# Opening phase reworked: first batch's normalisation and Gram product pipelined tile by tile, PE warm-up added, first batch's mix and routing schedule moved

A Trainium2 kernel in raw Bass, reviewed for correctness before it was run.

## The reference

~~~python
import numpy as np
import jax
import jax.numpy as jnp
def _softmax(x, axis=-1):
    return jax.nn.softmax(x, axis=axis)
def _gelu(x):
    return jax.nn.gelu(x, approximate=True)
def _silu(x):
    return jax.nn.silu(x)
def _sigmoid(x):
    return jax.nn.sigmoid(x)
def _layernorm(x, axis=-1, eps=1e-05):
    m = jnp.mean(x, axis=axis, keepdims=True)
    v = jnp.var(x, axis=axis, keepdims=True)
    return (x - m) / jnp.sqrt(v + eps)
def _scatter_add(tgt, idx, src, axis=0):
    return tgt.at[idx].add(src)
def _segment_sum(src, seg, n):
    return jax.ops.segment_sum(src, seg, n)
kernel_name = 'mk_sandwich_d1_jaxref_r4_a225a8'
def setup_inputs(seed: int=0):
    np.random.seed(seed)
    _w = jnp.asarray
    def _L0_attn_setup():
        import jax, jax.numpy as jnp
        import numpy as np
        import math
        B, N, D, H = (8, 1024, 256, 16)
        DH = D // H
        key = jax.random.key(seed)
        k1, k2, k3, k4 = jax.random.split(key, 4)
        s = 1.0 / math.sqrt(D)
        return {'x': jax.random.normal(k1, (B, N, D), dtype=jnp.float32), 'Wqk': jax.random.normal(k2, (D, D), dtype=jnp.float32) * s, 'Wv': jax.random.normal(k3, (D, D), dtype=jnp.float32) * s, 'Wo': jax.random.normal(k4, (D, D), dtype=jnp.float32) * s, 'tau': jnp.ones((H, 1, 1), dtype=jnp.float32)}
    _L0_attn_in = _L0_attn_setup()
    def _L0_ffn_setup():
        import jax, jax.numpy as jnp
        import numpy as np
        import math
        D_MODEL = 256
        D_FF = 1024
        NUM_EXPERTS = 8
        NUM_SHARED = 1
        E_ROUTED = NUM_EXPERTS - NUM_SHARED
        TOP_K = 2
        CAP_FACTOR = 1.25
        B, S = (4, 512)
        T = B * S
        CAPACITY = math.ceil(CAP_FACTOR * T * TOP_K / E_ROUTED)
        SHARED_SCALE = 1.0
        def _layernorm(x, g, b, eps=1e-05):
            mu = jnp.mean(x, axis=-1, keepdims=True)
            var = jnp.mean((x - mu) ** 2, axis=-1, keepdims=True)
            return (x - mu) * jax.lax.rsqrt(var + eps) * g + b
        key = jax.random.key(seed)
        ks = jax.random.split(key, 10)
        s = 0.02
        return {'x': jax.random.normal(ks[0], (B, S, D_MODEL), dtype=jnp.float32), 'ln_g': jnp.ones((D_MODEL,), jnp.float32), 'ln_b': jnp.zeros((D_MODEL,), jnp.float32), 'Wr': jax.random.normal(ks[1], (D_MODEL, E_ROUTED), jnp.float32) * s, 'W1': jax.random.normal(ks[2], (E_ROUTED, D_MODEL, D_FF), jnp.float32) * s, 'W3': jax.random.normal(ks[3], (E_ROUTED, D_MODEL, D_FF), jnp.float32) * s, 'W2': jax.random.normal(ks[4], (E_ROUTED, D_FF, D_MODEL), jnp.float32) * s, 'W1s': jax.random.normal(ks[5], (D_MODEL, D_FF), jnp.float32) * s, 'W3s': jax.random.normal(ks[6], (D_MODEL, D_FF), jnp.float32) * s, 'W2s': jax.random.normal(ks[7], (D_FF, D_MODEL), jnp.float32) * s}
    _L0_ffn_in = _L0_ffn_setup()
    _d = {'L0_attn_x': _L0_attn_in['x'], 'L0_attn_Wqk': _L0_attn_in['Wqk'], 'L0_attn_Wv': _L0_attn_in['Wv'], 'L0_attn_Wo': _L0_attn_in['Wo'], 'L0_attn_tau': _L0_attn_in['tau'], 'L0_ffn_ln_g': _L0_ffn_in['ln_g'], 'L0_ffn_ln_b': _L0_ffn_in['ln_b'], 'L0_ffn_Wr': _L0_ffn_in['Wr'], 'L0_ffn_W1': _L0_ffn_in['W1'], 'L0_ffn_W3': _L0_ffn_in['W3'], 'L0_ffn_W2': _L0_ffn_in['W2'], 'L0_ffn_W1s': _L0_ffn_in['W1s'], 'L0_ffn_W3s': _L0_ffn_in['W3s'], 'L0_ffn_W2s': _L0_ffn_in['W2s']}
    _x0 = _d['L0_attn_x']
    _d['L0_attn_x'] = jax.random.normal(jax.random.fold_in(jax.random.key(seed), 1), (4, 2048, 256), dtype=_x0.dtype)
    del _x0
    return _d
def reference(L0_attn_x, L0_attn_Wqk, L0_attn_Wv, L0_attn_Wo, L0_attn_tau, L0_ffn_ln_g, L0_ffn_ln_b, L0_ffn_Wr, L0_ffn_W1, L0_ffn_W3, L0_ffn_W2, L0_ffn_W1s, L0_ffn_W3s, L0_ffn_W2s):
    def _L0_attn_ref(x, Wqk, Wv, Wo, tau):
        import jax, jax.numpy as jnp
        import numpy as np
        import math
        B, N, D, H = (8, 1024, 256, 16)
        DH = D // H
        Bb, Nn, Dd = x.shape
        qk = x @ Wqk
        v = x @ Wv
        qk = jnp.transpose(qk, (0, 2, 1)).reshape(Bb, H, DH, Nn)
        v = jnp.transpose(v, (0, 2, 1)).reshape(Bb, H, DH, Nn)
        dot = jnp.einsum('bhdn,bhen->bhde', qk, qk)
        q2 = jnp.sum(qk * qk, axis=-1)
        logits = 2.0 * dot - q2[..., :, None] - q2[..., None, :]
        logits = logits / jnp.sqrt(jnp.asarray(Nn, dtype=x.dtype))
        logits = logits * tau
        attn = jax.nn.softmax(logits, axis=-1)
        w = jnp.einsum('bhde,bhen->bhdn', attn, v)
        out = jnp.transpose(w.reshape(Bb, Dd, Nn), (0, 2, 1))
        return out @ Wo
    def _L0_ffn_ref(x, ln_g, ln_b, Wr, W1, W3, W2, W1s, W3s, W2s):
        import jax, jax.numpy as jnp
        import numpy as np
        import math
        D_MODEL = 256
        D_FF = 1024
        NUM_EXPERTS = 8
        NUM_SHARED = 1
        E_ROUTED = NUM_EXPERTS - NUM_SHARED
        TOP_K = 2
        CAP_FACTOR = 1.25
        B, S = (4, 512)
        T = B * S
        CAPACITY = math.ceil(CAP_FACTOR * T * TOP_K / E_ROUTED)
        SHARED_SCALE = 1.0
        def _layernorm(x, g, b, eps=1e-05):
            mu = jnp.mean(x, axis=-1, keepdims=True)
            var = jnp.mean((x - mu) ** 2, axis=-1, keepdims=True)
            return (x - mu) * jax.lax.rsqrt(var + eps) * g + b
        Bx, Sx, D = x.shape
        Tn = Bx * Sx
        h = _layernorm(x, ln_g, ln_b).reshape(Tn, D)
        logits = h @ Wr
        top_vals, top_idx = jax.lax.top_k(logits, TOP_K)
        gates = jax.nn.softmax(top_vals, axis=-1)
        idx = top_idx.T.reshape(-1)
        gat = gates.T.reshape(-1)
        tok = jnp.tile(jnp.arange(Tn), TOP_K)
        onehot = jax.nn.one_hot(idx, E_ROUTED, dtype=jnp.int32)
        pos = jnp.sum(jnp.cumsum(onehot, axis=0) * onehot, axis=-1) - 1
        keep = pos < CAPACITY
        pos_c = jnp.where(keep, pos, CAPACITY)
        xe = jnp.zeros((E_ROUTED, CAPACITY, D), h.dtype).at[idx, pos_c].set(h[tok], mode='drop')
        a = jnp.einsum('ecd,edf->ecf', xe, W1)
        b = jnp.einsum('ecd,edf->ecf', xe, W3)
        ye = jnp.einsum('ecf,efd->ecd', jax.nn.silu(a) * b, W2)
        out_slots = ye[jnp.clip(idx, 0, E_ROUTED - 1), jnp.clip(pos_c, 0, CAPACITY - 1)]
        out_slots = out_slots * (gat * keep.astype(gat.dtype))[:, None]
        routed = jnp.zeros((Tn, D), h.dtype).at[tok].add(out_slots)
        shared = jax.nn.silu(h @ W1s) * (h @ W3s) @ W2s
        out = routed + SHARED_SCALE * shared
        return out.reshape(Bx, Sx, D)
    x = L0_attn_x
    x = x + _layernorm(_L0_attn_ref(_layernorm(x, axis=-1), L0_attn_Wqk, L0_attn_Wv, L0_attn_Wo, L0_attn_tau), axis=-1)
    x = x + _layernorm(_L0_ffn_ref(_layernorm(x, axis=-1), L0_ffn_ln_g, L0_ffn_ln_b, L0_ffn_Wr, L0_ffn_W1, L0_ffn_W3, L0_ffn_W2, L0_ffn_W1s, L0_ffn_W3s, L0_ffn_W2s), axis=-1)
    return x
_drawn_inputs = setup_inputs
def setup_inputs(seed=0):
    import zlib
    import numpy as np
    out = dict(_drawn_inputs(seed))
    spreads = {'L0_attn_tau': (1.0, 0.2), 'L0_ffn_ln_g': (1.0, 0.2), 'L0_ffn_ln_b': (0.0, 0.1)}
    factors = {}
    for name, (base, spread) in spreads.items():
        noise = np.random.default_rng([zlib.crc32(name.encode()), seed]).standard_normal(out[name].shape)
        drawn = base * np.exp(spread * noise) if base else spread * noise
        out[name] = jnp.asarray(drawn.astype(out[name].dtype))
    for name, factor in factors.items():
        out[name] = (out[name] * factor).astype(out[name].dtype)
    return out
~~~

## The kernel before

This version passed the check below.

Parts that the change does not touch are left out, as marked.

~~~python
from contextlib import ExitStack
import numpy as np
import concourse.bass as bass
from concourse import mybir
ALU = mybir.AluOpType
ACT = mybir.ActivationFunctionType
AX = mybir.AxisListType
F32 = mybir.dt.float32
F32R = mybir.dt.float32r
BF16 = mybir.dt.bfloat16
I32 = mybir.dt.int32
U32 = mybir.dt.uint32
P = 128
EPS = 1e-5
BIG = 3.0e38
OPEN = 4
TOP_K = 2
NOMINAL_TOKENS = 4 * 512
class Chain:
    def __init__(self, eng, sem, base):
        self.eng, self.sem, self.base, self.n = eng, sem, base, 0
    def step(self, ins):
        self.n += 1
        ins.then_inc(self.sem, 1)
    def settle(self):
        self.eng.wait_ge(self.sem, self.base + self.n)
    def link(self, ins):
        self.step(ins)
        self.settle()
def sandwich_kernel(nc, x_in, Wqk, Wv, Wo, tau, ln_g, ln_b, Wr, W1, W3, W2, W1s, W3s, W2s, x_turned, out):
    B, N, D = x_in.shape
    T = B * N
    H = tau.shape[0]
    DH = D // H
    KC = D // P
    HB = P // DH
    F = W1s.shape[1]
    FM = F // P
    E = Wr.shape[1]
    CAP = -(-int(NOMINAL_TOKENS * TOP_K * 5) // (4 * E))
    GT = 4
    GW = GT * P
    NT = T // P
    NG = T // GW
    GB = N // GW
    TB = N // P
    ST = -(-CAP // P)
    LASTW = CAP - (ST - 1) * P
    HELD = 2
    FIRST = NG - HELD
    HALF = ST // 2
    UW = D + 2
    TOK, GAP = D, D + 1
    SENT = 2 * GT * 16
    ROOM = ST * P
    SPARE = 3
    CLEAR = 4
    SENT_ROWS = 32 * SPARE * P
# ... lines 59 to 62 left out
    x2_d = nc.dram_tensor("x2_scratch", (T, D), F32, kind="Internal").ap()
    sent_d = nc.dram_tensor("sent_scratch", (SENT_ROWS + 2 * GT * 2 * P, UW), F32, kind="Internal").ap()
    sent_t = sent_d[0:SENT_ROWS, :].rearrange("(r p k) w -> p r (k w)", p=P, k=SPARE)
    y_d = nc.dram_tensor("y_scratch", (T + SPARE * P, D), F32, kind="Internal").ap()
    x2_t = x2_d.rearrange("(g t p) d -> g p t d", p=P, t=GT)
    y_t = y_d[0:T, :].rearrange("(g t p) d -> g p t d", p=P, t=GT)
    hT_d = nc.dram_tensor("hT_scratch", (NG, P, KC * GW), F32, kind="Internal").ap()
# ... lines 70 to 73 left out
    NZERO = HELD * GT + SPARE
    y_zero = y_d[FIRST * GW:T + SPARE * P, :].rearrange("(t p) d -> t p d", p=P)
    with ExitStack() as ctx:
        def sb(name, shape, dt=F32):
            return ctx.enter_context(nc.sbuf_tensor("sb_" + name, shape, dt))
        def sem(name):
            return ctx.enter_context(nc.semaphore(name))
        bank = [ctx.enter_context(nc.psum_tensor(f"bank{i}", [P, 512], F32)) for i in range(8)]
# ... lines 82 to 138 left out
        TX, TY = 6, 6
# ... lines 140 to 195 left out
        dve_go = sem("dve_go")
        sp_go = sem("sp_go")
        wv_in = sem("wv_in")
        const_in = sem("const_in")
        vec_in = sem("vec_in")
        tau_in = sem("tau_in")
        const_ok = sem("const_ok")
        tau_ok = sem("tau_ok")
        wvT_ps = sem("wvT_ps")
        wvT_ok = sem("wvT_ok")
        x_in_s = [sem(f"x_in{i}") for i in range(2)]
        a_chain = sem("a_chain")
        a_var = sem("a_var")
        a_rstd = sem("a_rstd")
        xn_ok = sem("xn_ok")
        xhi_ok = sem("xhi_ok")
        xlo_ok = sem("xlo_ok")
        xT_in = [sem(f"xT_in{i}") for i in range(GB)]
        xthi_ok = sem("xthi_ok")
        xtlo_ok = sem("xtlo_ok")
        g_done = sem("g_done")
        m_chain = sem("m_chain")
        m_pe = sem("m_pe")
        m_act = sem("m_act")
        m_dve = sem("m_dve")
        o_ok = sem("o_ok")
        o_half = sem("o_half")
        lno_half = sem("lno_half")
        x2_half = sem("x2_half")
        u_half = sem("u_half")
        first_hi = sem("first_hi")
# ... lines 227 to 292 left out
        NCONST = 21
        H_LOADS = 16 * (GB - 1)
        MA, MP, MD = 6, 6, 5
        PIECES = 6
# ... lines 297 to 331 left out
        def stored(s):
            return sum((n + HELD) % 2 == s for n in range(FIRST))
        NCH = NG + 2 * E
        def piece(j, wset, stage):
            if j < 4:
                return wup_hi[wset][:, j // 2, j % 2, :], wup_lo[wset][:, j // 2, j % 2, :], stage[j % 3]
            m0 = (j - 4) * (FM // 2)
            return (wdn_hi[wset][:, m0:m0 + FM // 2, :], wdn_lo[wset][:, m0:m0 + FM // 2, :],
                    stage[j % 3].rearrange("p (m d) -> p m d", d=D))
        LAST0 = 10
        BESIDE = min((2 * FM * HELD - LAST0) // 2, NG - 1)
        LAST_AT = [LAST0 + 2 * (g * (2 * FM * HELD - LAST0) // (2 * BESIDE)) for g in range(BESIDE)]
        PLACES = 2 * FM * GB
        BEFORE = 56
        END = 2 * FM * FIRST
        schedule = [[] for _ in range(BEFORE + END)]
        def put(b, origin, q, names):
            for name, at in names:
                schedule[BEFORE + origin + at].append((name, b, q))
        X_STEPS = (("x_stats", 0), ("x_norm", 3), ("x_high", 4), ("x_part", 5), ("x_gram", 7))
        T_STEPS = (("x_turned", (13, 16, 18, 20)), ("x_keep", (16, 18, 21, 23)), ("x_low", (17, 19, 22, 24)))
        M_STEPS = ("m_gram", "m_turn", "m_sym", "m_times_wqk", "m_keep_t", "m_dots", "m_keep_s", "m_diag", "m_rowdiag",
                   "m_logits", "m_exp", "m_softmax", "m_times_wo", "m_keep_n", "m_times_wv", "m_high", "m_low")
        X_FIRST_AT = (("x_stats", (8, 9, 11, 13)), ("x_norm", (10, 12, 14, 15)), ("x_gram", (10, 12, 14, 15)),
                      ("x_turned", (14, 14, 14, 15)), ("x_keep", (16, 18, 24, 26)), ("x_low", (19, 20, 34, 34)))
        M_FIRST_AT = (20, 22, 23, 24, 25, 26, 27, 28, 30, 31, 32, 33, 34, 35, 36, 36, 37)
        M_AT_PLACES = (0, 1, 1, 2, 2, 3, 3, 4, 5, 5, 6, 7, 8, 8, 9, 9, 10)
        O_STEPS = (("o_mix", 0), ("o_stats", 1), ("o_norm", 3), ("o_apply", 3), ("o_add", 5), ("u_stats", 7),
                   ("u_norm", 9), ("u_turn0", 11), ("u_turn1", 12), ("u_route", 14), ("u_copy", 15))
        O_NAMES = [name for name, _ in O_STEPS]
        R_NAMES = ("r_top", "r_next", "u_count", "u_slot", "u_place")
        def put_routing(b, origin, pairs, firsts):
            for pair in range(2):
                put(b, origin, pair, zip(R_NAMES, pairs[pair]))
            for q in range(GB):
                put(b, origin, q, [(f"u_send{t}", firsts[q] + t) for t in range(GT)])
        for name, places in X_FIRST_AT:
            for q, at in enumerate(places):
                put(0, -BEFORE, q, [(name, at)])
        put(0, -BEFORE, 0, zip(M_STEPS, M_FIRST_AT))
        put(0, -BEFORE, 0, [("scale_taus", 25)])
        for j, at in enumerate((17, 19, 19, 29, 33, 34)):
            put(0, -BEFORE, j, [("w_first", at)])
        for j, at in enumerate((19, 24, 24, 34, 38, 38)):
            put(0, -BEFORE, j, [("w_first_low", at)])
        for j, at in ((3, 21), (4, 22), (5, 23)):
            put(0, -BEFORE, j, [("w_load", at)])
        for k, at in enumerate((21, 23, 24, 31, 42, 46, 50, 54)):
            put(0, -BEFORE, k, [("clear", at)])
        put(0, -BEFORE, 0, [("silu_ready", 38)])
        for q, places in enumerate(((-14, -13, -12, -12, -11, -10, -8, -7, -6, 1, 2),
                                    (-13, -4, -3, -3, -1, 0, 2, 4, 5, 7, 8),
                                    (-9, 0, 2, 2, 4, 6, 8, 9, 10, 12, 13),
                                    (5, 7, 9, 9, 11, 12, 14, 15, 16, 18, 19))):
            put(0, 0, q, zip(O_NAMES, places))
        put(0, 0, 0, [("h_first", -5)])
        put_routing(0, 0, ((8, 8, 11, 11, 12), (21, 23, 26, 27, 28)), (13, 17, 33, 37))
        X_AT, MIX_AT = (None, 14, 72, 131), (None, 46, 105, 164)
        for b in range(1, B):
            put(b, X_AT[b] - 8 if b > 1 else 0, 0, [("x_first", 0)])
            for q in range(GB):
                put(b, X_AT[b] + 4 * q, q, X_STEPS)
                put(b, X_AT[b], q, [(name, places[q]) for name, places in T_STEPS])
            put(b, MIX_AT[b] - 12, 0, zip(M_STEPS, M_AT_PLACES))
            for q in range(GB):
                put(b, MIX_AT[b] + 5 * q, q, O_STEPS)
            if b < B - 1:
                put_routing(b, MIX_AT[b], ((21, 21, 23, 24, 25), (32, 34, 38, 39, 40)), (27, 31, 46, 50))
            else:
                put_routing(b, MIX_AT[b], ((21, 21, 23, 24, 25), (31, 31, 33, 33, 34)), (26, 30, 35, 39))
        for j in range(PIECES):
            put(B - 1, 0, j, [("w_next", 157 if j < 3 else 181 + 2 * j), ("w_high", 182 + 2 * j), ("w_low", 184 + 2 * j)])
        put(B - 1, 0, 0, [("indices", 200)])
        def o_bank(b, q):
            return 2 if isinstance(b, int) and b == 0 and q == 1 else 4
        WEIGHTS_AT = (1, 3, 5, 7, 9, 11)
        LOW_BEHIND = 2
        def opens(b, q):
            return b == 0 and q == 0
        def attend(steps, place):
            for name, b, q in schedule[BEFORE + place]:
                if name in steps:
                    steps[name](b, q)
        CLEARS = 32 // CLEAR
        block = ctx.enter_context(nc.Block())
        @block.sync
        def _(sp):
# ... lines 419 to 438 left out
            def load_turned(b, q):
                if b == 0 and q < 2:
                    return
                if b > 0 and q > 1:
                    sp.wait_ge(xtlo_ok, b * GB + (q - 1))
                    sp.sem_inc(sp_go, 1)
                sp.wait_ge(xn_ok, OPEN + b * GB + (q % 2 + 3))
                sp.sem_inc(sp_go, 1)
                sp.dma_start(turned_at(b, q), xT_t[b][:, :, q * GW:(q + 1) * GW]).then_inc(xT_in[q], 16)
# ... lines 448 to 452 left out
            def next_x(b, q):
                if b > 0 and q < 2:
                    sp.wait_ge(xn_ok, OPEN + b * GB + (q + 1))
                    sp.sem_inc(sp_go, 1)
                    load_x(b, q + 2)
# ... lines 458 to 524 left out
            for j in (1, 2):
                w_load(0, j)
            weight(wr, Wr, vec_in)
            with nc.allow_non_contiguous_dma(reason="vectors of 256 values"):
                for dst, src in ((gcol, ln_g), (bcol, ln_b)):
                    sp.dma_start(dst[:, :], src.rearrange("(k p) -> p k", p=P)).then_inc(vec_in, 16)
                for h in range(HB):
                    src = tau.rearrange("(k h) a b -> (a b) h k", h=HB)[:, h, :]
                    sp.dma_start(taus[h * DH:(h + 1) * DH, :], src.broadcast_to([DH, KC])).then_inc(tau_in, 16)
            sp.wait_ge(const_ok, NCONST)
            for place in range(-BEFORE, 0):
                attend(steps, place)
            def shared_places(n):
                b, j = n // GB, n % GB
                for place in range(2 * FM):
                    if place == (6 if n == 0 else 2) and j < GB - 1 and n + 1 < FIRST:
                        load_h(b, j + 1)
                    if place == 6 and n > 0:
                        store_y(*divmod(n - 1, GB))
                    attend(steps, 2 * FM * n + place)
            for n in range(FIRST):
                shared_places(n)
            store_y(B - 1, GB - HELD - 1)
            for j in range(NZERO):
                sp.dma_start(y_zero[j], zrow[:, :]).then_inc(spare_out, 16)
            with sp.Fori(0, E - 1) as e:
                for j in range(PIECES):
                    load_piece(e + 2, j, [W1[e + 1], W3[e + 1]], W2[e + 1], stage_later)
            def load_held(h):
                sp.wait_ge(hlo_ok, held_chunk(h).n)
                sp.dma_start(flat_h(hfull), hT_d[FIRST + h]).then_inc(h_in, 16)
            load_held(0)
            for j in range(PIECES):
# ... lines 558 to 586 left out
        def _(pool):
            v = nc.gpsimd
            n_const = [0]
            def made(ins, settle=False):
                n_const[0] += 1
                ins.then_inc(const_ok, 1)
                if settle:
                    pool.wait_ge(const_ok, n_const[0])
            made(v.memset(mhalf[:, :], -0.5))
            made(v.memset(ones[:, :], 1.0))
# ... lines 597 to 625 left out
            def x_rstd(b, q):
                pool.wait_ge(a_var, b * GB + (q + 1))
                v.tensor_tensor(rstdX[:, q % 2, :], veX[:, q, :], mhalf[:, :], ALU.pow).then_inc(a_rstd, 1)
            def o_rstd(b, q):
                pool.wait_ge(b_var, b * GB + (q + 1))
# ... lines 631 to 634 left out
            def u_send(t):
                def step(b, q):
                    if t == 0:
                        pool.wait_ge(r_slot, OPEN + b * 2 + (q // 2 + 1))
# ... lines 639 to 733 left out
        def _(act_e):
            s = nc.scalar
            def x_high(b, q):
                act_e.wait_ge(xn_ok, OPEN + b * GB + (q + 1))
                act_e.wait_ge(g_done, OPEN + b * GB + q - 1)
                s.activation(xx[q % 2][:, :, 0, :], xnorm[q % 2][:, :, :], ACT.Copy).then_inc(xhi_ok, 1)
# ... lines 740 to 744 left out
            def m_step(dst, src, ready, count, func=ACT.Copy):
                def step(b, q):
                    act_e.wait_ge(ready, b * (MP if ready is m_pe else MD) + count)
                    s.activation(dst, src, func).then_inc(m_act, 1)
# ... lines 749 to 770 left out
            def u_keep(k):
                def step(b, q):
                    if opens(b, q) and k == 1:
                        return
# ... lines 775 to 811 left out
            def high_piece(w, j, wset, stage):
                if j == 0:
# ... lines 814 to 816 left out
                    elif not (isinstance(w, int) and w == 0):
                        act_e.wait_ge(dn_done, OPEN + w * (2 * FM) + FM * (FIRST - 4))
                hi, lo, src = piece(j, wset, stage)
                act_e.wait_ge(stage_in[j % 3], w * 32 + 16 * (j // 3 + 1))
# ... lines 821 to 868 left out
            def silu_ready(b, q):
                act_e.wait_ge(const_ok, NCONST)
                s.activation(nothing[:, :], ones[:, 0:1], ACT.Silu)
            steps["h_first"] = h_first
# ... lines 873 to 893 left out
            def last_pass(place):
                at = place - place % 2 - 2
                if at in LAST_AT:
                    last_norm(LAST_AT.index(at), place % 2)
            held_chunks(body, last_pass)
            high(held_chunk(HELD - 1), FM - 1)
            take_y(held_chunk(HELD - 1))
            for g in range(sum(at + 2 < 2 * FM * HELD for at in LAST_AT), NG):
                for half in range(2):
                    last_norm(g, half)
        @block.tensor
        def _(pe):
            t_ = nc.tensor
            def three(o, a_hi, a_lo, b_hi, b_lo, start, stop):
                t_.matmul(o, a_lo, b_hi, start=start, stop=False, skip_group_check=True)
                t_.matmul(o, a_hi, b_lo, start=False, stop=False, skip_group_check=True)
                return t_.matmul(o, a_hi, b_hi, start=False, stop=stop, skip_group_check=True)
            def x_gram(b, q):
                if b == 0:
                    pe.wait_ge(xn_ok, OPEN + (q + 1))
                else:
                    pe.wait_ge(xlo_ok, OPEN + (b - 1) * GB + (q + 1))
                if q == 0:
                    pe.wait_ge(lno_ok, OPEN + b * GB)
                for t in range(GT):
                    for k in range(KC):
                        if b == 0:
                            a, o, c = xnorm[q % 2][:, t, :], k * P, D
                        else:
                            a, o, c = xx[q % 2][:, t, :, :].rearrange("p h d -> p (h d)"), k * P, 2 * D
                        ins = t_.matmul(bank[4 + k][:, o:c], a[:, k * P:(k + 1) * P], a[:, o:c],
                                        start=(q == 0 and t == 0), stop=(q == GB - 1 and t == GT - 1))
                ins.then_inc(g_done, 1)
            def m_turn(b, q):
                pe.wait_ge(m_act, OPEN + b * MA + 1)
                if b == 0:
                    pe.wait_ge(wvT_ok, 1)
                else:
                    pe.wait_ge(r_read, OPEN + b * 2)
                    for k, c in ((0, 0), (0, 1), (1, 1)):
                        t_.transpose(bank[6][:, k * D + c * P:k * D + (c + 1) * P], gs[:, c, D + k * P:D + (k + 1) * P],
                                     ident[:, :])
                    pe.wait_ge(m_chain, b * 9 + 1)
                o = 0 if b == 0 else D
                t_.transpose(bank[6][:, o:o + P], gf[:, 0, P:D], ident[:, :]).then_inc(m_pe, 1)
            def m_times_wqk(b, q):
                if b == 0:
# ... lines 941 to 944 left out
                for c in (1, 0):
                    if b == 0 and c == 0:
                        pe.wait_ge(m_dve, 1)
                    for k in range(KC):
                        ins = t_.matmul(bank[4][:, c * D:(c + 1) * D], gf[:, k, c * P:(c + 1) * P], wqk[:, k, :],
                                        start=(k == 0), stop=(k == KC - 1))
                ins.then_inc(m_pe, 1)
# ... lines 952 to 958 left out
            def m_rowdiag(b, q):
                pe.wait_ge(m_dve, b * MD + 2)
                t_.matmul(bank[5][:, 0:KC * P], ones[:, :], hr[:, 0, KC * P:2 * KC * P],
                          start=True, stop=True).then_inc(m_pe, 1)
            def m_times_wo(b, q):
                pe.wait_ge(m_dve, b * MD + 4)
# ... lines 965 to 1002 left out
            def u_turn(k):
                def step(b, q):
                    if opens(b, q):
                        first_turn(k)
# ... lines 1007 to 1076 left out
            def down(c, m):
                pe.wait_ge(alo_ok, OPEN + c.n * FM + (m + 1))
                if m == 0:
                    pe.wait_ge(y_sb, OPEN + c.n)
                    if isinstance(c.n, int) and c.n == 0:
                        pe.wait_ge(lno_ok, OPEN + 2)
                        pe.wait_ge(w_lo, c.opening)
                for t, w in enumerate(c.widths):
                    cols = slice(t * P, t * P + w)
                    ins = three(bank[2 + t // 2][0:w, (t % 2) * D:(t % 2 + 1) * D],
                                act_hi[:, m % 4, cols], act_lo[:, m % 4, cols],
                                wdn_hi[c.wset][:, m, :], wdn_lo[c.wset][:, m, :],
                                m == 0 and t % 2 == 0, m == FM - 1)
                ins.then_inc(dn_done, 1)
            def body(prev, c, nxt, between=lambda place: None):
                first_wide = c.wide and prev is not None and not prev.wide
                for m in range(FM):
                    up(c, m, first_wide)
                    between(2 * m)
                    if m in (4, 5) and nxt is not None and nxt.expert is not None:
                        turn(nxt, m - 4)
                    if m >= 2:
                        down(c, m - 2)
                    elif prev is not None:
                        down(prev, m + FM - 2)
                    between(2 * m + 1)
            pe.wait_ge(const_ok, NCONST)
            pe.wait_ge(wv_in, 16)
            for k in range(KC):
                for c in range(KC):
                    ins = t_.matmul(bank[6][:, k * D:(k + 1) * D], tsb[:, c, k * P:(k + 1) * P], center[:, c, :],
                                    start=(c == 0), stop=(c == KC - 1))
            ins.then_inc(wvT_ps, 1)
            def keep_clock(step, n):
                def paced(b, q):
                    step(b, q)
                    for _ in range(n.get((b, q), 0)):
                        t_.matmul(bank[0][:, 0:P], onesb[:, :], onesb[:, :], start=True, stop=True)
                return paced
            opening_steps = dict(steps)
            for name, n in (("m_times_wqk", {(0, 0): 5}), ("m_dots", {(0, 0): 10}), ("m_rowdiag", {(0, 0): 60}),
                            ("m_times_wo", {(0, 0): 5}), ("m_times_wv", {(0, 0): 12}), ("o_mix", {(0, 1): 25, (0, 2): 35}),
                            ("u_turn1", {(0, 0): 36})):
                opening_steps[name] = keep_clock(steps[name], n)
            for place in range(-BEFORE, 0):
                attend(opening_steps, place)
            for prev, c, nxt in first_chunks():
                body(prev, c, nxt, lambda place: attend(steps, 2 * FM * c.n + place))
            routed_chunks(pe, body)
            held_chunks(body)
# ... lines 1127 to 1129 left out
        def _(dve):
            v = nc.vector
            SQ = float(np.sqrt(np.float32(N)))
            def stats(ch, src, st_, mv_, between=lambda t: None):
                for t in range(GT):
                    between(t)
                    ins = v.bn_stats(st_[:, t, :], src(t))
                ch.link(ins)
                dve.sem_inc(dve_go, 1)
                for t in range(GT):
                    ins = v.bn_aggr(mv_[:, t, :], st_[:, t, :])
                ch.link(ins)
            def x_from(b, q):
                return x2[:, q, :, :] if b == 0 and q < 2 else xin[:, q % 2, :, :]
            def x_stats(b, q):
                if b == 0 and q < 2:
                    dve.wait_ge(xres_in[q], 16)
                else:
                    dve.wait_ge(x_in_s[q % 2], b * (8 * GB) + 16 * (q // 2 + 1))
                ch = Chain(dve, a_chain, (b * GB + q) * 2)
                x = x_from(b, q)
                stats(ch, lambda t: x[:, t, :], stX[:, q % 2, :, :], mvX[:, q % 2, :, :])
                v.tensor_scalar(veX[:, q, :], mvX[:, q % 2, :, 1], EPS, None, ALU.add).then_inc(a_var, 1)
            def x_norm(b, q):
                g = b * GB + q
                dve.wait_ge(a_rstd, g + 1)
                if g < GB + 2:
                    dve.wait_ge(g_done, OPEN + g - 1)
                else:
                    dve.wait_ge(xhi_ok, OPEN + g - GB - 1)
                    dve.wait_ge(xlo_ok, OPEN + g - GB - 1)
                for t in range(GT):
                    ins = v.tensor_scalar(xnorm[q % 2][:, t, :], x_from(b, q)[:, t, :], mvX[:, q % 2, t, 0:1],
                                          rstdX[:, q % 2, t:t + 1],
                                          ALU.subtract, ALU.mult)
                ins.then_inc(xn_ok, 1)
            def x_low(b, q):
                cols = slice(q * GW, (q + 1) * GW)
                dve.wait_ge(xthi_ok, b * GB + (q + 1))
                v.tensor_tensor(xT_lo[:, :, cols], turned_at(b, q), xT_hi[:, :, cols].bitcast(F32),
                                ALU.subtract).then_inc(xtlo_ok, 1)
            M_AT = {"turn": 0, "logits": 1, "softmax": 6}
            M_STEPS = 9
            gflat = flat4(gf)
            def m_sum(b, q):
                ch = Chain(dve, m_chain, b * M_STEPS + M_AT["turn"])
                if b == 0:
                    dve.wait_ge(g_done, OPEN + GB)
                    ch.step(v.tensor_copy(gf[:, 1, P:D], bank[5][:, P:D]))
                    return
                dve.wait_ge(m_act, OPEN + b * MA + 1)
                dve.wait_ge(sent[0], b * SENT)
                dve.wait_ge(ut_ps, OPEN + b * (2 * GB))
                v.tensor_tensor(gf[:, 1, P:D], gs[:, 1, P:D], gs[:, 1, D + P:2 * D], ALU.add)
                v.tensor_copy(gf[:, 1, 0:P], gs[:, 1, D:D + P])
                ch.step(v.tensor_tensor(gf[:, 0, :], gs[:, 0, 0:D], gs[:, 0, D:2 * D], ALU.add))
            def m_sym(b, q):
                dve.wait_ge(m_chain, b * M_STEPS + 1)
                dve.wait_ge(m_pe, b * MP + 1)
                if b == 0:
                    v.tensor_copy(gf[:, 1, 0:P], bank[6][:, 0:P]).then_inc(m_dve, 1)
                    return
                v.tensor_tensor(gflat, gflat, bank[6][:, :], ALU.add).then_inc(m_dve, 1)
            def m_diag(b, q):
                dve.wait_ge(m_act, OPEN + b * MA + 3)
# ... lines 1195 to 1232 left out
            def o_stats(b, q):
# ... lines 1234 to 1240 left out
                v.scalar_tensor_tensor(out=veB[:, :], in0=veX[:, q, :], scalar=EPS, in1=mvB[:, :, 1],
                                       op0=ALU.mult, op1=ALU.add).then_inc(b_var, 1)
            def o_norm(b, q):
                dve.wait_ge(b_rstd, b * GB + (q + 1))
                v.scalar_tensor_tensor(out=nbiasB[:, :], in0=mvB[:, :, 0], scalar=-1.0, in1=rstdB[:, :],
                                       op0=ALU.mult, op1=ALU.mult).then_inc(b_nb, 1)
            def x_part(b, q):
                dve.wait_ge(xhi_ok, OPEN + (b - 1) * GB + (q + 1))
                v.tensor_tensor(xx[q % 2][:, :, 1, :], xnorm[q % 2][:, :, :], xx[q % 2][:, :, 0, :].bitcast(F32),
                                ALU.subtract).then_inc(xlo_ok, 1)
            def add_half(h):
                dve.wait_ge((lno_half, lno_ok)[h], (1, OPEN + 1)[h])
                cut = slice(2 * h, 2 * h + 2)
                v.tensor_tensor(x2[:, 0, cut, :], ln_o[:, cut, :], x2[:, 0, cut, :], ALU.add).then_inc((x2_half, x2_ok)[h], 1)
                dve.wait_ge((x2_half, x2_ok)[h], (1, OPEN + 1)[h])
            def o_add(b, q):
                if opens(b, q):
                    dve.wait_ge(xres_in[0], 16)
                    return
                dve.wait_ge(lno_ok, OPEN + b * GB + (q + 1))
                dve.wait_ge(xres_in[q % 2], b * (16 * (GB // 2)) + 16 * (q // 2 + 1))
                v.tensor_tensor(x2[:, q % 2, :, :], ln_o[:, :, :], x2[:, q % 2, :, :], ALU.add).then_inc(x2_ok, 1)
            def u_stats(b, q):
                ch = Chain(dve, u_chain, (b * GB + q) * 2)
                if not opens(b, q):
                    dve.wait_ge(x2_ok, OPEN + b * GB + (q + 1))
                stats(ch, lambda t: x2[:, q % 2, t, :], st2, mv2,
                      lambda t: add_half(t // 2) if opens(b, q) and t % 2 == 0 else None)
                v.tensor_scalar(ve2[:, :], mv2[:, :, 1], 1.0 + EPS, EPS * EPS, ALU.mult, ALU.add).then_inc(b_var2, 1)
            def u_norm(b, q):
                g = b * GB + q
# ... lines 1272 to 1290 left out
            def first_keep(b, q):
                if opens(b, q):
                    dve.wait_ge(ut_ps, OPEN + 2)
                    dve.wait_ge(vec_in, 48)
                    v.tensor_scalar(hfull[:, 1, :], bank[7][:, :], gcol[:, 1:2], bcol[:, 1:2],
                                    ALU.mult, ALU.add).then_inc(hT_ok, 1)
            R_STEPS, S_STEPS = 9, 8
            def u_copy(b, q):
# ... lines 1299 to 1309 left out
            def r_top(b, pair):
# ... lines 1311 to 1313 left out
                v.scalar_tensor_tensor(out=lg[:, :, :], in0=oh[:, :, 0, :], scalar=-BIG, in1=lg[:, :, :],
                                       op0=ALU.mult, op1=ALU.add).then_inc(r_top_ok, 1)
            def r_next(b, pair):
                ch = Chain(dve, r_chain, (b * 2 + pair) * R_STEPS + 5)
# ... lines 1318 to 1322 left out
            def u_slot(b, pair):
                ch = Chain(dve, s_chain, (b * 2 + pair) * S_STEPS)
                over_t = carry[:, :, :].rearrange("p (a c) e -> p a c e", a=1).broadcast_to([P, 2 * GT, 2, E])
                dve.wait_ge(r_cnt, b * 2 + (pair + 1))
                ch.link(v.tensor_tensor(place_of[:, :, :, :], counts[pair].rearrange("p (t c e) -> p t c e", c=2, e=E), over_t,
                                        ALU.add))
                ch.link(v.tensor_tensor(carry[:, :, :], carry[:, :, :], totals[pair].rearrange("p (c e) -> p c e", e=E),
                                        ALU.add))
                dve.sem_inc(r_read, 1)
            def u_place(b, pair):
                ch = Chain(dve, s_chain, (b * 2 + pair) * S_STEPS + 2)
                by_tile = lambda a: a.rearrange("p t c e -> p (t c) e")
                ch.link(v.scalar_tensor_tensor(out=by_tile(lost[:, :, :, :]), in0=by_tile(place_of[:, :, :, :]),
                                               scalar=float(ROOM),
                                               in1=lostid[:, :, :].rearrange("p g (t b) -> p (g t) b", b=1
                                                                             ).broadcast_to([P, 2 * GT * 2, E]),
                                               op0=ALU.is_ge, op1=ALU.mult))
                ch.link(v.scalar_tensor_tensor(out=place_of[:, :, :, :], in0=place_of[:, :, :, :], scalar=float(ROOM - 1),
                                               in1=base[:, :, :].rearrange("p (a c) e -> p a c e", a=1
                                                                           ).broadcast_to([P, 2 * GT, 2, E]),
                                               op0=ALU.min, op1=ALU.add))
                ch.link(v.tensor_tensor(place_of[:, :, :, :], place_of[:, :, :, :], lost[:, :, :, :], ALU.max))
                ch.link(v.tensor_tensor(place_of[:, :, :, :], place_of[:, :, :, :], oh[:, :, :, :], ALU.mult))
                ch.link(v.tensor_reduce(pos[:, :, :], place_of[:, :, :, :], AX.X, ALU.add))
                ch.step(v.tensor_copy(sendto[:, 2 * pair:2 * pair + 2, :, :].rearrange("p q t c -> p (q t) c"),
                                      pos[:, :, :]))
                ch.settle()
                dve.sem_inc(r_slot, 1)
            steps = {"x_stats": x_stats, "x_norm": x_norm, "x_part": x_part, "x_low": x_low, "o_add": o_add,
                     "m_turn": m_sum, "m_sym": m_sym, "m_diag": m_diag, "m_logits": m_logits,
                     "m_softmax": m_softmax, "m_low": m_low, "o_stats": o_stats, "o_norm": o_norm,
                     "u_stats": u_stats, "u_norm": u_norm, "u_turn1": first_keep, "u_copy": u_copy, "r_top": r_top, "r_next": r_next,
                     "u_slot": u_slot, "u_place": u_place}
            def low_piece(w, j, wset, stage):
                hi, lo, src = piece(j, wset, stage)
                dve.wait_ge(w_hi, w * PIECES + (j + 1))
                v.tensor_tensor(lo, src, hi.bitcast(F32), ALU.subtract).then_inc(w_lo, 1)
            def prep(c):
                if c.expert is not None:
                    par = 1 - c.wset
                    dve.wait_ge(gathered[c.slot], c.landed)
                    if not (isinstance(c.expert, int) and c.expert < 2):
                        dve.wait_ge(added[c.slot], c.expert * (16 * HALF) - 16 * HALF)
                    v.tensor_copy(scur[:, par, c.slot, :], rows[:, c.slot, 0:HALF, TOK]).then_inc(e_dst, 1)
# ... lines 1367 to 1376 left out
            def gates(c):
                par, cols = 1 - c.wset, bass.ds(c.expert * ST + c.slot * HALF, HALF)
                ch = Chain(dve, e_chain, c.x * 3)
                ex = exd[:, par, c.slot, :]
                dve.wait_ge(e_exp, c.x + 1)
# ... lines 1382 to 1387 left out
                v.scalar_tensor_tensor(out=gate[:, par, c.slot, :], in0=gdif[:, :], scalar=1.0, in1=grec[:, :],
                                       op0=ALU.add, op1=ALU.mult).then_inc(e_gate, 1)
            def body(prev, c, nxt, between=lambda place: None):
                for m in range(FM):
# ... lines 1392 to 1405 left out
            def scale_taus(b, q):
                dve.wait_ge(const_ok, NCONST)
                dve.wait_ge(tau_in, 16 * HB)
                v.tensor_scalar(taus[:, :], taus[:, :], 1.0 / SQ, None, ALU.mult).then_inc(tau_ok, 1)
# ... lines 1410 to 1443 left out
            def last_stats(g):
                y = last_y[g % TY]
                dve.wait_ge(t_y[g % TY], 16 * (g // TY + 1))
                if g >= FIRST:
                    dve.wait_ge(y_sb, OPEN + NCH - HELD + (g - FIRST) + 1)
                    v.tensor_tensor(flat4(y), flat4(y), flat4(ysb[:, (g - FIRST) % 2, :, :]), ALU.add).then_inc(t_sum, 1)
                    dve.wait_ge(t_sum, g - FIRST + 1)
                if g > 0:
                    dve.wait_ge(t_nb, g)
                stats(Chain(dve, t_chain, 2 * g), lambda t: y[:, t, :], st, mv)
                v.tensor_scalar(veA[:, :], mv[:, :, 1], EPS, None, ALU.add).then_inc(t_var, 1)
            def last_bias(g):
                dve.wait_ge(t_rstd, g + 1)
                v.scalar_tensor_tensor(out=t_bias[g % 3], in0=mv[:, :, 0], scalar=-1.0, in1=t_scale[g % 3],
                                       op0=ALU.mult, op1=ALU.mult).then_inc(t_nb, 1)
            def last_add(g):
                dve.wait_ge(t_x[g % TX], 16 * (g // TX + 1))
                dve.wait_ge(t_act, g + 1)
                x, y = flat4(last_x[g % TX]), flat4(last_y[g % TY])
                v.tensor_tensor(x, x, y, ALU.add).then_inc(t_ok, 1)
            def last_step(g, part):
                if part == 0:
# ... lines 1466 to 1481 left out
_INS = ['L0_attn_x', 'L0_attn_Wqk', 'L0_attn_Wv', 'L0_attn_Wo', 'L0_attn_tau', 'L0_ffn_ln_g', 'L0_ffn_ln_b',
        'L0_ffn_Wr', 'L0_ffn_W1', 'L0_ffn_W3', 'L0_ffn_W2', 'L0_ffn_W1s', 'L0_ffn_W3s', 'L0_ffn_W2s']
def kernel(**inputs):
# ... lines 1485 to 1490 left out
    for name in _INS:
        a = _np.ascontiguousarray(inputs[name])
        arrays[f"in_{name}_dram"] = a
        args.append(nc.dram_tensor(f"in_{name}_dram", a.shape, _mybir.dt.from_np(a.dtype), kind="ExternalInput").ap())
    turned = _np.ascontiguousarray(_np.asarray(inputs["L0_attn_x"]).transpose(0, 2, 1))
    arrays["in_x_turned_dram"] = turned
    args.append(nc.dram_tensor("in_x_turned_dram", turned.shape, _mybir.dt.from_np(turned.dtype), kind="ExternalInput").ap())
    shape = arrays["in_L0_attn_x_dram"].shape
    args.append(nc.dram_tensor("out_0_dram", shape, _mybir.dt.float32, kind="ExternalOutput").ap())
# ... lines 1500 to 1503 left out
~~~

## The change

The change shortens the opening of the kernel. The tensor engine starts on each normalised tile of batch 0 as soon as VectorE has written it, signalled by a new semaphore `xn_tile`. Quarter 1's statistics are split into `x_stats` and `x_sums`, so that quarter 0's normalisation can run between them. A run of throwaway matmuls on `onesb` warms the PE clock while inputs load, and the batch 0 places for mixing, layer norm, routing and the first `load_h` move later to fit the new timing.

~~~diff
--- before.py
+++ after.py
@@ -207,8 +207,9 @@
         a_chain = sem("a_chain")
         a_var = sem("a_var")
         a_rstd = sem("a_rstd")
         xn_ok = sem("xn_ok")
+        xn_tile = sem("xn_tile")
         xhi_ok = sem("xhi_ok")
         xlo_ok = sem("xlo_ok")
         xT_in = [sem(f"xT_in{i}") for i in range(GB)]
         xthi_ok = sem("xthi_ok")
@@ -351,9 +352,9 @@
         X_STEPS = (("x_stats", 0), ("x_norm", 3), ("x_high", 4), ("x_part", 5), ("x_gram", 7))
         T_STEPS = (("x_turned", (13, 16, 18, 20)), ("x_keep", (16, 18, 21, 23)), ("x_low", (17, 19, 22, 24)))
         M_STEPS = ("m_gram", "m_turn", "m_sym", "m_times_wqk", "m_keep_t", "m_dots", "m_keep_s", "m_diag", "m_rowdiag",
                    "m_logits", "m_exp", "m_softmax", "m_times_wo", "m_keep_n", "m_times_wv", "m_high", "m_low")
-        X_FIRST_AT = (("x_stats", (8, 9, 11, 13)), ("x_norm", (10, 12, 14, 15)), ("x_gram", (10, 12, 14, 15)),
+        X_FIRST_AT = (("x_stats", (8, 9, 11, 13)), ("x_norm", (9, 12, 14, 15)), ("x_gram", (10, 12, 14, 15)),
                       ("x_turned", (14, 14, 14, 15)), ("x_keep", (16, 18, 24, 26)), ("x_low", (19, 20, 34, 34)))
         M_FIRST_AT = (20, 22, 23, 24, 25, 26, 27, 28, 30, 31, 32, 33, 34, 35, 36, 36, 37)
         M_AT_PLACES = (0, 1, 1, 2, 2, 3, 3, 4, 5, 5, 6, 7, 8, 8, 9, 9, 10)
         O_STEPS = (("o_mix", 0), ("o_stats", 1), ("o_norm", 3), ("o_apply", 3), ("o_add", 5), ("u_stats", 7),
@@ -367,11 +368,12 @@
                 put(b, origin, q, [(f"u_send{t}", firsts[q] + t) for t in range(GT)])
         for name, places in X_FIRST_AT:
             for q, at in enumerate(places):
                 put(0, -BEFORE, q, [(name, at)])
+        put(0, -BEFORE, 1, [("x_sums", 10)])
         put(0, -BEFORE, 0, zip(M_STEPS, M_FIRST_AT))
         put(0, -BEFORE, 0, [("scale_taus", 25)])
-        for j, at in enumerate((17, 19, 19, 29, 33, 34)):
+        for j, at in enumerate((17, 19, 19, 29, 33, 36)):
             put(0, -BEFORE, j, [("w_first", at)])
         for j, at in enumerate((19, 24, 24, 34, 38, 38)):
             put(0, -BEFORE, j, [("w_first_low", at)])
         for j, at in ((3, 21), (4, 22), (5, 23)):
@@ -379,14 +381,14 @@
         for k, at in enumerate((21, 23, 24, 31, 42, 46, 50, 54)):
             put(0, -BEFORE, k, [("clear", at)])
         put(0, -BEFORE, 0, [("silu_ready", 38)])
         for q, places in enumerate(((-14, -13, -12, -12, -11, -10, -8, -7, -6, 1, 2),
-                                    (-13, -4, -3, -3, -1, 0, 2, 4, 5, 7, 8),
-                                    (-9, 0, 2, 2, 4, 6, 8, 9, 10, 12, 13),
-                                    (5, 7, 9, 9, 11, 12, 14, 15, 16, 18, 19))):
+                                    (-13, -4, 0, 0, 1, 2, 4, 5, 6, 8, 9),
+                                    (-9, 4, 6, 6, 7, 8, 10, 11, 12, 14, 15),
+                                    (7, 9, 11, 11, 13, 14, 16, 17, 18, 20, 21))):
             put(0, 0, q, zip(O_NAMES, places))
         put(0, 0, 0, [("h_first", -5)])
-        put_routing(0, 0, ((8, 8, 11, 11, 12), (21, 23, 26, 27, 28)), (13, 17, 33, 37))
+        put_routing(0, 0, ((10, 12, 13, 13, 14), (23, 25, 28, 29, 30)), (15, 19, 35, 39))
         X_AT, MIX_AT = (None, 14, 72, 131), (None, 46, 105, 164)
         for b in range(1, B):
             put(b, X_AT[b] - 8 if b > 1 else 0, 0, [("x_first", 0)])
             for q in range(GB):
@@ -536,9 +538,9 @@
                 attend(steps, place)
             def shared_places(n):
                 b, j = n // GB, n % GB
                 for place in range(2 * FM):
-                    if place == (6 if n == 0 else 2) and j < GB - 1 and n + 1 < FIRST:
+                    if place == (8 if n == 0 else 2) and j < GB - 1 and n + 1 < FIRST:
                         load_h(b, j + 1)
                     if place == 6 and n > 0:
                         store_y(*divmod(n - 1, GB))
                     attend(steps, 2 * FM * n + place)
@@ -908,15 +910,15 @@
                 t_.matmul(o, a_lo, b_hi, start=start, stop=False, skip_group_check=True)
                 t_.matmul(o, a_hi, b_lo, start=False, stop=False, skip_group_check=True)
                 return t_.matmul(o, a_hi, b_hi, start=False, stop=stop, skip_group_check=True)
             def x_gram(b, q):
-                if b == 0:
-                    pe.wait_ge(xn_ok, OPEN + (q + 1))
-                else:
+                if b > 0:
                     pe.wait_ge(xlo_ok, OPEN + (b - 1) * GB + (q + 1))
                 if q == 0:
                     pe.wait_ge(lno_ok, OPEN + b * GB)
                 for t in range(GT):
+                    if b == 0:
+                        pe.wait_ge(*((xn_tile, q * (GT - 1) + (t + 1)) if t < GT - 1 else (xn_ok, OPEN + (q + 1))))
                     for k in range(KC):
                         if b == 0:
                             a, o, c = xnorm[q % 2][:, t, :], k * P, D
                         else:
@@ -1099,8 +1101,11 @@
                         down(c, m - 2)
                     elif prev is not None:
                         down(prev, m + FM - 2)
                     between(2 * m + 1)
+            pe.wait_ge(const_ok, 3)
+            for _ in range(70):
+                t_.matmul(bank[0][:, 0:P], onesb[:, :], onesb[:, :], start=True, stop=True)
             pe.wait_ge(const_ok, NCONST)
             pe.wait_ge(wv_in, 16)
             for k in range(KC):
                 for c in range(KC):
@@ -1147,10 +1152,22 @@
                 else:
                     dve.wait_ge(x_in_s[q % 2], b * (8 * GB) + 16 * (q // 2 + 1))
                 ch = Chain(dve, a_chain, (b * GB + q) * 2)
                 x = x_from(b, q)
+                if b == 0 and q == 1:
+                    for t in range(GT):
+                        ins = v.bn_stats(stX[:, 1, t, :], x[:, t, :])
+                    ch.step(ins)
+                    return
                 stats(ch, lambda t: x[:, t, :], stX[:, q % 2, :, :], mvX[:, q % 2, :, :])
                 v.tensor_scalar(veX[:, q, :], mvX[:, q % 2, :, 1], EPS, None, ALU.add).then_inc(a_var, 1)
+            def x_sums(b, q):
+                ch = Chain(dve, a_chain, (b * GB + q) * 2 + 1)
+                ch.settle()
+                for t in range(GT):
+                    ins = v.bn_aggr(mvX[:, 1, t, :], stX[:, 1, t, :])
+                ch.link(ins)
+                v.tensor_scalar(veX[:, q, :], mvX[:, 1, :, 1], EPS, None, ALU.add).then_inc(a_var, 1)
             def x_norm(b, q):
                 g = b * GB + q
                 dve.wait_ge(a_rstd, g + 1)
                 if g < GB + 2:
@@ -1161,8 +1178,10 @@
                 for t in range(GT):
                     ins = v.tensor_scalar(xnorm[q % 2][:, t, :], x_from(b, q)[:, t, :], mvX[:, q % 2, t, 0:1],
                                           rstdX[:, q % 2, t:t + 1],
                                           ALU.subtract, ALU.mult)
+                    if b == 0 and t < GT - 1:
+                        ins.then_inc(xn_tile, 1)
                 ins.then_inc(xn_ok, 1)
             def x_low(b, q):
                 cols = slice(q * GW, (q + 1) * GW)
                 dve.wait_ge(xthi_ok, b * GB + (q + 1))
@@ -1347,9 +1366,9 @@
                 ch.step(v.tensor_copy(sendto[:, 2 * pair:2 * pair + 2, :, :].rearrange("p q t c -> p (q t) c"),
                                       pos[:, :, :]))
                 ch.settle()
                 dve.sem_inc(r_slot, 1)
-            steps = {"x_stats": x_stats, "x_norm": x_norm, "x_part": x_part, "x_low": x_low, "o_add": o_add,
+            steps = {"x_stats": x_stats, "x_sums": x_sums, "x_norm": x_norm, "x_part": x_part, "x_low": x_low, "o_add": o_add,
                      "m_turn": m_sum, "m_sym": m_sym, "m_diag": m_diag, "m_logits": m_logits,
                      "m_softmax": m_softmax, "m_low": m_low, "o_stats": o_stats, "o_norm": o_norm,
                      "u_stats": u_stats, "u_norm": u_norm, "u_turn1": first_keep, "u_copy": u_copy, "r_top": r_top, "r_next": r_next,
                      "u_slot": u_slot, "u_place": u_place}
~~~

## The check

The check is the build for the chip, then a run in the instruction-level simulator with its race detector on. The run must end, and the outputs must be finite and agree with the reference within bounds. The ways it can end:

A. it passes
B. a data race: two accesses to the same memory (SBUF, PSUM or DRAM) that nothing orders, a PSUM bank conflict among them
C. a semaphore race: a wait that different increments can meet, or an increment or clear that is not ordered with a wait and can change what the wait sees
D. deadlock or hang: instructions wait on each other for ever, whether the build finds the cycle, the simulator stops, or the run times out
E. NaN or inf turns up in an output or on the way
F. wrong values: finite, but they differ from the reference by more than the check allows
G. a read of memory that was never written or still holds another tile's data, or an access out of bounds
H. the build refuses the kernel: no space, an operand or instruction that the hardware rules do not allow, or a check of the builder such as low-precision accumulation
I. the chip stops the program with an error

## The review, before the run

**`a_chain` after the split.** Quarter 0 takes `a_chain` to 2. For quarter 1, `x_stats` now makes one `ch.step`, giving 3, and returns. `x_sums` builds its Chain at base (0+1)*2+1 = 3, so `ch.settle()` waits for exactly that increment. Its `ch.link` then reaches 4. Quarter 2 starts at base 4, as before. All increments and waits are on VectorE and in order. The skipped `dve.sem_inc(dve_go, 1)` matters only if something counts `dve_go`; no visible line waits on it.

**Buffers of the split.** VectorE's order is stats 0, bn_stats 1, norm 0, sums 1, stats 2, norm 1, stats 3, norm 2, norm 3. `stX[:, 1]` is next written in stats 3, after `x_sums` has settled. `mvX[:, 0]` is overwritten in stats 2, after norm 0, as before. `rstdX[:, 0]` is rewritten by Pool only after `a_var` reaches 3, which follows norm 0.

**Pool against VectorE.** `x_rstd(0,1)` waits for `a_var` 2, which now comes from `x_sums`. Norm 0 needs only `a_rstd` 1, and Pool supplies that before it blocks, so there is no cycle.

**`xn_tile`.** Each batch 0 quarter increments it three times, for t = 0 to 2, and the fourth tile increments `xn_ok`. The waits are `q * (GT - 1) + (t + 1)`, that is 1..3, 4..6, 7..9 and 10..12, then `xn_ok` at OPEN+q+1. There is one producer, in order, and the total is 12. No instruction gets two increments, because `t < GT - 1` excludes the last. Tiles are disjoint bytes. Reuse of `xnorm[q % 2]` is still held by `g_done >= OPEN + g - 1`.

**Warm-up matmuls.** They write `bank[0][:, 0:P]`, which `keep_clock` already uses throughout the opening, and each has start and stop set. Later PE writes to that bank follow in order. The operand needs `onesb` to be complete at `const_ok` 3. The first two `made` calls are `mhalf` and `ones`; the third lies in omitted lines. If it is not the `onesb` memset, this is an unordered or unwritten read. This place deserves the least trust. The specific constant 3 suggests it was taken from the list.

**Batch 0 mix schedule, PSUM.**
- Quarter 1 holds banks 2 and 3 until `o_apply` at place 0. `down(c, 0)` runs between places 4 and 5 and still waits for `lno_ok` OPEN+2.
- `o_apply(0,2)` at 6 precedes `o_mix(0,3)` at 7 in banks 4 and 5. This ScalarE-to-PE gap of one place already exists as `m_keep_t` to `m_dots`, at 36 and 37.
- `x_gram(1,0)` at 21 follows `o_apply(0,3)` at 11.

**Single-buffered statistics.**
- `o_add(1)` at 1 precedes `o_stats(2)` at 4, and `o_add(2)` at 7 precedes `o_stats(3)` at 9. So `rstdB`, `nbiasB` and `ln_o` are free before they are rewritten.
- `u_norm` at 4, 10 and 16 precedes the next `u_stats` at 8 and 14, which covers `mv2` and `ve2`.
- `veX` is read by `o_stats(0,3)` at 9 and rewritten from place 14.

**Routing.**
- `u_copy(1)` 9, `r_top` 10, `r_next` 12, `u_count` and `u_slot` 13, `u_place` 14, `u_send` 15. The next `u_copy(2)` is at 15, so `lg` and `r_chain` stay in order.
- PE order is unchanged, with `u_count(0)` between `u_turn1(2)` and `u_route(2)`.
- Pair 1 runs at 23, 25, 28, 29 and 30, before its sends from 35. Of the sends, `m_sum` of batch 1 at 35 waits only for quarter 0's (`sent[0]`), which stand at places 15 to 18.

**`load_h`.** `u_turn1(0,1)` moves from 5 to 6 and the load from 6 to 8, so SP still issues it after the turn. A cycle would need the chunk 1 conversion before place 8. That code is omitted; a conversion so early looks unlikely.

**Weights.** Piece 5 is made high at 36 on ScalarE and low at 38 on VectorE. Piece order is kept, and `w_hi` guards it.

**Numerics.** The real arithmetic is unchanged; only its timing moves.

Chances: A 88, B 3, C 1, D 4, E 1, F 1, G 1, H 1, I 0.

Forecast: A.

## The result

The version passed the check. It also gave the right result on a Trainium2 chip.

## An earlier try

An earlier version of this change deadlocked:

~~~text
DeadlockException: Deadlock detected!
simulate(): machine quiescent with 61 timeline(s) still parked — deadlock:
  core 0 I-10123: parked on SemWait { wait: SyncWait { sync_type: semaphore, id: 129, ant_name: Some("m_act"), wait_mode: sem_ge_imm, wait_value: Some(7), wait_reg: None }, receive_overhead_ns: 7 }
  core 0 I-10125: parked on DeviceAcquire { device: Engine { engine: DVE, component: WAIT_STAGE }, role: OTHER, parts: DeviceParts { mask: 65535, mode: 0 } }
  core 0 I-10127: parked on DeviceAcquire { device: Engine { engine: DVE, component: WAIT_STAGE }, role: OTHER, parts: DeviceParts { mask: 65535, mode: 0 } }
  core 0 I-10129: parked on DeviceAcquire { device: Engine { engine: DVE, component: WAIT_STAGE }, role: OTHER, parts: DeviceParts { mask: 65535, mode: 0 } }
  core 0 I-10131: parked on DeviceAcquire { device: Engine { engine: DVE, component: WAIT_STAGE }, role: OTHER, parts: DeviceParts { mask: 65535, mode: 0 } }
  core 0 I-10133: parked on DeviceAcquire { device: Engine { engine: DVE, component: WAIT_STAGE }, role: OTHER, parts: DeviceParts { mask: 65535, mode: 0 } }
[cut]
~~~

From that version to this one:

~~~diff
--- before.py
+++ after.py
@@ -376,19 +376,19 @@
             put(0, -BEFORE, j, [("w_first", at)])
         for j, at in enumerate((19, 24, 24, 34, 38, 38)):
             put(0, -BEFORE, j, [("w_first_low", at)])
         for j, at in ((3, 21), (4, 22), (5, 23)):
             put(0, -BEFORE, j, [("w_load", at)])
         for k, at in enumerate((21, 23, 24, 31, 42, 46, 50, 54)):
             put(0, -BEFORE, k, [("clear", at)])
         put(0, -BEFORE, 0, [("silu_ready", 38)])
         for q, places in enumerate(((-14, -13, -12, -12, -11, -10, -8, -7, -6, 1, 2),
-                                    (-13, -4, 0, 0, 1, 3, 5, 6, 7, 9, 10),
+                                    (-13, -4, 0, 0, 1, 2, 4, 5, 6, 8, 9),
                                     (-9, 4, 6, 6, 7, 8, 10, 11, 12, 14, 15),
                                     (7, 9, 11, 11, 13, 14, 16, 17, 18, 20, 21))):
             put(0, 0, q, zip(O_NAMES, places))
         put(0, 0, 0, [("h_first", -5)])
         put_routing(0, 0, ((10, 12, 13, 13, 14), (23, 25, 28, 29, 30)), (15, 19, 35, 39))
         X_AT, MIX_AT = (None, 14, 72, 131), (None, 46, 105, 164)
         for b in range(1, B):
             put(b, X_AT[b] - 8 if b > 1 else 0, 0, [("x_first", 0)])
             for q in range(GB):
@@ -533,19 +533,19 @@
                 for h in range(HB):
                     src = tau.rearrange("(k h) a b -> (a b) h k", h=HB)[:, h, :]
                     sp.dma_start(taus[h * DH:(h + 1) * DH, :], src.broadcast_to([DH, KC])).then_inc(tau_in, 16)
             sp.wait_ge(const_ok, NCONST)
             for place in range(-BEFORE, 0):
                 attend(steps, place)
             def shared_places(n):
                 b, j = n // GB, n % GB
                 for place in range(2 * FM):
-                    if place == (6 if n == 0 else 2) and j < GB - 1 and n + 1 < FIRST:
+                    if place == (8 if n == 0 else 2) and j < GB - 1 and n + 1 < FIRST:
                         load_h(b, j + 1)
                     if place == 6 and n > 0:
                         store_y(*divmod(n - 1, GB))
                     attend(steps, 2 * FM * n + place)
             for n in range(FIRST):
                 shared_places(n)
             store_y(B - 1, GB - HELD - 1)
             for j in range(NZERO):
                 sp.dma_start(y_zero[j], zrow[:, :]).then_inc(spare_out, 16)
@@ -730,19 +730,19 @@
             scatter(E - 1, 0, 0)
             scatter(E - 1, 1, 0)
             for g in range(NG):
                 pool.wait_ge(t_var, g + 1)
                 v.tensor_tensor(t_scale[g % 3], veA[:, :], mhalf[:, :], ALU.pow).then_inc(t_rstd, 1)
         @block.scalar
         def _(act_e):
             s = nc.scalar
             def x_high(b, q):
-                act_e.wait_ge(xn_ok, OPEN + (b - 1) * GB + (q + 1))
+                act_e.wait_ge(xn_ok, OPEN + b * GB + (q + 1))
                 act_e.wait_ge(g_done, OPEN + b * GB + q - 1)
                 s.activation(xx[q % 2][:, :, 0, :], xnorm[q % 2][:, :, :], ACT.Copy).then_inc(xhi_ok, 1)
             def x_keep(b, q):
                 cols = slice(q * GW, (q + 1) * GW)
                 act_e.wait_ge(xT_in[q], 16 * (b + 1))
                 act_e.wait_ge(o_ok, OPEN + (b - 1) * GB + (q + 1))
                 s.activation(xT_hi[:, :, cols], turned_at(b, q), ACT.Copy).then_inc(xthi_ok, 1)
             def m_step(dst, src, ready, count, func=ACT.Copy):
                 def step(b, q):
@@ -911,19 +911,19 @@
                 t_.matmul(o, a_hi, b_lo, start=False, stop=False, skip_group_check=True)
                 return t_.matmul(o, a_hi, b_hi, start=False, stop=stop, skip_group_check=True)
             def x_gram(b, q):
                 if b > 0:
                     pe.wait_ge(xlo_ok, OPEN + (b - 1) * GB + (q + 1))
                 if q == 0:
                     pe.wait_ge(lno_ok, OPEN + b * GB)
                 for t in range(GT):
                     if b == 0:
-                        pe.wait_ge(xn_tile, q * GT + (t + 1))
+                        pe.wait_ge(*((xn_tile, q * (GT - 1) + (t + 1)) if t < GT - 1 else (xn_ok, OPEN + (q + 1))))
                     for k in range(KC):
                         if b == 0:
                             a, o, c = xnorm[q % 2][:, t, :], k * P, D
                         else:
                             a, o, c = xx[q % 2][:, t, :, :].rearrange("p h d -> p (h d)"), k * P, 2 * D
                         ins = t_.matmul(bank[4 + k][:, o:c], a[:, k * P:(k + 1) * P], a[:, o:c],
                                         start=(q == 0 and t == 0), stop=(q == GB - 1 and t == GT - 1))
                 ins.then_inc(g_done, 1)
             def m_turn(b, q):
@@ -1173,22 +1173,21 @@
                 if g < GB + 2:
                     dve.wait_ge(g_done, OPEN + g - 1)
                 else:
                     dve.wait_ge(xhi_ok, OPEN + g - GB - 1)
                     dve.wait_ge(xlo_ok, OPEN + g - GB - 1)
                 for t in range(GT):
                     ins = v.tensor_scalar(xnorm[q % 2][:, t, :], x_from(b, q)[:, t, :], mvX[:, q % 2, t, 0:1],
                                           rstdX[:, q % 2, t:t + 1],
                                           ALU.subtract, ALU.mult)
-                    if b == 0:
+                    if b == 0 and t < GT - 1:
                         ins.then_inc(xn_tile, 1)
-                if b > 0:
-                    ins.then_inc(xn_ok, 1)
+                ins.then_inc(xn_ok, 1)
             def x_low(b, q):
                 cols = slice(q * GW, (q + 1) * GW)
                 dve.wait_ge(xthi_ok, b * GB + (q + 1))
                 v.tensor_tensor(xT_lo[:, :, cols], turned_at(b, q), xT_hi[:, :, cols].bitcast(F32),
                                 ALU.subtract).then_inc(xtlo_ok, 1)
             M_AT = {"turn": 0, "logits": 1, "softmax": 6}
             M_STEPS = 9
             gflat = flat4(gf)
             def m_sum(b, q):
~~~

## Which parts matter

Each of these was run through the same check:

- the change without its part at lines 912 to 919 (from `if b == 0:`) of the kernel before: passed the check

## Why

**The coarse count is kept.** The riskiest part is the split of batch 0's ready signal. `x_norm` now raises `xn_tile` for t = 0 to 2, under `if b == 0 and t < GT - 1:`. It still ends every quarter of every batch with `ins.then_inc(xn_ok, 1)`, so `xn_ok` rises once per quarter as before. Its other visible readers keep valid thresholds: `x_high` on ScalarE, and `next_x` and `load_turned` on SP.

**What the earlier try decides.** There, batch 0 raised only `xn_tile`, and `xn_ok` rose only for b > 0. `x_high`'s threshold was lowered to match, but `load_turned` was not touched. In code order:

- SP at opening place 14 reaches `x_turned` for (0, 2). Its wait is `OPEN + b * GB + (q % 2 + 3)` = 7, and `xn_ok` stays at 4.
- ScalarE at place 24 reaches `x_keep` for (0, 2), which needs the `xT_in[2]` load that SP has not issued. `m_keep_s`, the third of its six `m_act` increments, comes later, at place 27.
- VectorE at place 28 reaches `m_diag` and waits for `m_act` at `OPEN + b * MA + 3` = 7. This is the wait printed in the message.
- The first `x_norm` that would raise `xn_ok` is batch 1's, at place 17 of the main phase. That lies behind `m_diag` in VectorE's stream.

So VectorE waits for ScalarE, ScalarE for SP, and SP for an increment that lies later on VectorE. The SP and ScalarE links are read from the code; the message as cut shows only VectorE. The step tables of SP and ScalarE are left out, so those links go by step names.

**Tile counts.** Batch 0 gives 4 × 3 = 12 increments of `xn_tile`. The waits `q * (GT - 1) + (t + 1)` are 1–3, 4–6, 7–9 and 10–12, and the fourth tile is covered by `xn_ok`. Keeping the earlier `q * GT + (t + 1)` with three increments per quarter would have asked for 13 at q = 3 and hung (not run).

The run without the `x_gram` part passed. The quarter-level `xn_ok` wait is therefore enough for correctness, and the tile waits only let TensorE start earlier. The matmul order and the `start` and `stop` flags do not change.

**Split statistics.** Quarter 1's `x_stats` steps `a_chain` from 2 to 3. `x_sums` has base (0 + 1) * 2 + 1 = 3, so `ch.settle()` waits for that `bn_stats` and `ch.link` reaches 4, where quarter 2 begins. A base of 2 would have let `bn_aggr` run with no wait on its input (not run). The Trainium skill's page "VectorE: DVE Perf Modes" says the per-instruction drain does not make a same-engine read-after-write safe; its measured cases had no instruction between the two, while here quarter 0's `x_norm` stands between.

Pool is not in a cycle. From Pool, `x_norm` for quarter 0 needs only `a_rstd` 1, while `a_var` 2 comes after it, from `x_sums`.

**Warm-up.** The 70 matmuls write `bank[0][:, 0:P]` with `start=True, stop=True`, a place that `keep_clock` already uses as scratch. They read `onesb` after `const_ok` 3. The third constant is in left-out lines; the pass supports its being `onesb`.

**Moved places.** `load_h` for chunk 1 goes from place 6 to 8, and `u_turn1` for (0, 1) goes from 5 to 6. `load_h` runs before `attend` at its place, so leaving it at 6 would have put it ahead of that step. The earlier try had 6 against a turn at 7.

**Not settled.** Whether that placement was a second fault is open, since VectorE stopped at opening place 28, well before it. No run isolates the warm-up, the `x_sums` split or the schedule moves.

## On a chip

The simulator pass does not show whether the 70 warm-up matmuls raise the PE clock in time. The Trainium skill's page "TensorE: Matmul & The Clock Gate" says the activity window is free-running, so the switch point varies from run to run. That concerns speed only; the chip run shown gave the right result, and no timing is shown.

## The review in hindsight

The forecast was right. The deciding step was the count under `xn_tile`: three increments per quarter, waits 1 to 12, "the fourth tile increments `xn_ok`". The `a_chain` arithmetic for `x_sums` and the order of `load_h` against the turn also hold.

There is one real flaw. The review named only TensorE's use of `xn_ok` and never listed its other waiters. `x_high`, `next_x` and `load_turned` all wait on it, and `load_turned` asks for `OPEN + b * GB + (q % 2 + 3)` already in batch 0. That is where, as read from the code, the earlier try broke, so the suspicion most worth raising was passed over, although the code closes it.

The place given least trust, `const_ok` 3, could not be checked from the visible lines and turned out harmless. The deadlock route that the review left open was an omitted chunk conversion, not the readers of `xn_ok`.

## What to carry to other kernels

When a coarse ready signal is refined into a finer one, list every waiter of the old semaphore on every engine, DMA queues included, before dropping or moving an increment. Here, keeping the coarse increment on the last piece left the other waiters' counts as they were. Check also that the last piece's completion implies that of the earlier pieces: for separate DMAs it need not, by the Trainium skill's page "DMA: Bandwidth & Descriptors". If the number of increments per trip changes, recompute the wait formula with it. In a deadlock message the parked wait may be the far end of the chain, so follow each engine's stream backwards to the count that never rose.
